# Rescheduling the first layer norm's statistics and one softmax normalisation group within the batch step, on VectorE and GpSimd

A Trainium2 kernel in raw Bass, reviewed for correctness before it was run.

## The reference

~~~python
import numpy as np
import jax
import jax.numpy as jnp
def _softmax(x, axis=-1):
    return jax.nn.softmax(x, axis=axis)
def _gelu(x):
    return jax.nn.gelu(x, approximate=True)
def _silu(x):
    return jax.nn.silu(x)
def _sigmoid(x):
    return jax.nn.sigmoid(x)
def _layernorm(x, axis=-1, eps=1e-05):
    m = jnp.mean(x, axis=axis, keepdims=True)
    v = jnp.var(x, axis=axis, keepdims=True)
    return (x - m) / jnp.sqrt(v + eps)
def _scatter_add(tgt, idx, src, axis=0):
    return tgt.at[idx].add(src)
def _segment_sum(src, seg, n):
    return jax.ops.segment_sum(src, seg, n)
kernel_name = 'mk_seq_preln_d1_jaxref_r4_785af5'
def setup_inputs(seed: int=0):
    np.random.seed(seed)
    _w = jnp.asarray
    def _L0_attn_setup():
        import jax, jax.numpy as jnp
        import numpy as np
        SEQLEN, K, OLDK, HEADS = (512, 256, 256, 16)
        BASE = 10000.0
        def rope(x):
            t = x.shape[1]
            half = K // 2
            theta = 1.0 / BASE ** (jnp.arange(half, dtype=jnp.float32) / half)
            ang = jnp.arange(t, dtype=jnp.float32)[:, None] * theta[None, :]
            cos, sin = (jnp.cos(ang), jnp.sin(ang))
            xr = x.reshape(x.shape[0], t, half, 2)
            xe, xo = (xr[..., 0], xr[..., 1])
            re = xe * cos - xo * sin
            im = xe * sin + xo * cos
            return jnp.stack([re, im], axis=-1).reshape(x.shape)
        key = jax.random.key(seed)
        ks = jax.random.split(key, 5)
        b = 4
        x = jax.random.normal(ks[0], (b, SEQLEN, OLDK), jnp.float32)
        sc_in = 1.0 / np.sqrt(OLDK).astype(np.float32)
        Wq = jax.random.normal(ks[1], (K, OLDK), jnp.float32) * sc_in
        Wk = jax.random.normal(ks[2], (K, OLDK), jnp.float32) * sc_in
        Wv = jax.random.normal(ks[3], (K, OLDK), jnp.float32) * sc_in
        Wu = jax.random.normal(ks[4], (K, K), jnp.float32) * (1.0 / np.sqrt(K).astype(np.float32))
        bu = jnp.zeros((K,), jnp.float32)
        return {'x': x, 'Wq': Wq, 'Wk': Wk, 'Wv': Wv, 'Wu': Wu, 'bu': bu}
    _L0_attn_in = _L0_attn_setup()
    def _L0_ffn_setup():
        import jax, jax.numpy as jnp
        import numpy as np
        DIM = 256
        def _reference_tuple_inner(x, W_r, W_k, W_v, mu_r, mu_k):
            B, T, C = x.shape
            x_prev = jnp.concatenate([jnp.zeros((B, 1, C), x.dtype), x[:, :-1, :]], axis=1)
            xr = mu_r * x + (1.0 - mu_r) * x_prev
            xk = mu_k * x + (1.0 - mu_k) * x_prev
            r = jax.nn.sigmoid(jnp.einsum('btc,dc->btd', xr, W_r))
            k = jnp.einsum('btc,dc->btd', xk, W_k)
            k_act = jnp.square(jax.nn.relu(k))
            out = r * jnp.einsum('btc,dc->btd', k_act, W_v)
            new_state = x[:, -1, :]
            return (out, new_state)
        key = jax.random.key(seed)
        ks = jax.random.split(key, 6)
        B, T, C = (8, 512, DIM)
        x = jax.random.normal(ks[0], (B, T, C), dtype=jnp.float32)
        s = 1.0 / np.sqrt(C)
        W_r = jax.random.uniform(ks[1], (C, C), jnp.float32, -s, s)
        W_k = jax.random.uniform(ks[2], (C, C), jnp.float32, -s, s)
        W_v = jax.random.uniform(ks[3], (C, C), jnp.float32, -s, s)
        mu_r = jax.random.uniform(ks[4], (C,), jnp.float32)
        mu_k = jax.random.uniform(ks[5], (C,), jnp.float32)
        return {'x': x, 'W_r': W_r, 'W_k': W_k, 'W_v': W_v, 'mu_r': mu_r, 'mu_k': mu_k}
    _L0_ffn_in = _L0_ffn_setup()
    _d = {'L0_attn_x': _L0_attn_in['x'], 'L0_attn_Wq': _L0_attn_in['Wq'], 'L0_attn_Wk': _L0_attn_in['Wk'], 'L0_attn_Wv': _L0_attn_in['Wv'], 'L0_attn_Wu': _L0_attn_in['Wu'], 'L0_attn_bu': _L0_attn_in['bu'], 'L0_ffn_W_r': _L0_ffn_in['W_r'], 'L0_ffn_W_k': _L0_ffn_in['W_k'], 'L0_ffn_W_v': _L0_ffn_in['W_v'], 'L0_ffn_mu_r': _L0_ffn_in['mu_r'], 'L0_ffn_mu_k': _L0_ffn_in['mu_k']}
    _x0 = _d['L0_attn_x']
    _d['L0_attn_x'] = jax.random.normal(jax.random.fold_in(jax.random.key(seed), 1), (32, 512, 256), dtype=_x0.dtype)
    del _x0
    return _d
def reference(L0_attn_x, L0_attn_Wq, L0_attn_Wk, L0_attn_Wv, L0_attn_Wu, L0_attn_bu, L0_ffn_W_r, L0_ffn_W_k, L0_ffn_W_v, L0_ffn_mu_r, L0_ffn_mu_k):
    def _L0_attn_ref(x, Wq, Wk, Wv, Wu, bu):
        import jax, jax.numpy as jnp
        import numpy as np
        SEQLEN, K, OLDK, HEADS = (512, 256, 256, 16)
        BASE = 10000.0
        def rope(x):
            t = x.shape[1]
            half = K // 2
            theta = 1.0 / BASE ** (jnp.arange(half, dtype=jnp.float32) / half)
            ang = jnp.arange(t, dtype=jnp.float32)[:, None] * theta[None, :]
            cos, sin = (jnp.cos(ang), jnp.sin(ang))
            xr = x.reshape(x.shape[0], t, half, 2)
            xe, xo = (xr[..., 0], xr[..., 1])
            re = xe * cos - xo * sin
            im = xe * sin + xo * cos
            return jnp.stack([re, im], axis=-1).reshape(x.shape)
        b, t, _ = x.shape
        h = HEADS
        s = K // h
        q = rope(x @ Wq.T)
        k = rope(x @ Wk.T)
        v = x @ Wv.T
        q = q.reshape(b, t, h, s).transpose(0, 2, 1, 3)
        k = k.reshape(b, t, h, s).transpose(0, 2, 1, 3)
        v = v.reshape(b, t, h, s).transpose(0, 2, 1, 3)
        dot = jnp.einsum('bhqd,bhkd->bhqk', q, k) / jnp.sqrt(jnp.float32(s))
        att = jax.nn.softmax(dot, axis=-1)
        out = jnp.einsum('bhqk,bhkd->bhqd', att, v)
        out = out.transpose(0, 2, 1, 3).reshape(b, t, h * s)
        return out @ Wu.T + bu
    def _L0_ffn_ref(x, W_r, W_k, W_v, mu_r, mu_k):
        import jax, jax.numpy as jnp
        import numpy as np
        DIM = 256
        def _reference_tuple_inner(x, W_r, W_k, W_v, mu_r, mu_k):
            B, T, C = x.shape
            x_prev = jnp.concatenate([jnp.zeros((B, 1, C), x.dtype), x[:, :-1, :]], axis=1)
            xr = mu_r * x + (1.0 - mu_r) * x_prev
            xk = mu_k * x + (1.0 - mu_k) * x_prev
            r = jax.nn.sigmoid(jnp.einsum('btc,dc->btd', xr, W_r))
            k = jnp.einsum('btc,dc->btd', xk, W_k)
            k_act = jnp.square(jax.nn.relu(k))
            out = r * jnp.einsum('btc,dc->btd', k_act, W_v)
            new_state = x[:, -1, :]
            return (out, new_state)
        return _reference_tuple_inner(x, W_r, W_k, W_v, mu_r, mu_k)[0]
    x = L0_attn_x
    x = x + _L0_attn_ref(_layernorm(x, axis=-1), L0_attn_Wq, L0_attn_Wk, L0_attn_Wv, L0_attn_Wu, L0_attn_bu)
    x = x + _L0_ffn_ref(_layernorm(x, axis=-1), L0_ffn_W_r, L0_ffn_W_k, L0_ffn_W_v, L0_ffn_mu_r, L0_ffn_mu_k)
    return x
_drawn_inputs = setup_inputs
def setup_inputs(seed=0):
    import zlib
    import numpy as np
    out = dict(_drawn_inputs(seed))
    spreads = {'L0_attn_bu': (0.0, 0.1)}
    factors = {'L0_ffn_W_r': 3.16, 'L0_ffn_mu_r': 6.411}
    for name, (base, spread) in spreads.items():
        noise = np.random.default_rng([zlib.crc32(name.encode()), seed]).standard_normal(out[name].shape)
        drawn = base * np.exp(spread * noise) if base else spread * noise
        out[name] = jnp.asarray(drawn.astype(out[name].dtype))
    for name, factor in factors.items():
        out[name] = (out[name] * factor).astype(out[name].dtype)
    return out
~~~

## The kernel before

This version passed the check below.

Parts that the change does not touch are left out, as marked.

~~~python
from contextlib import ExitStack
import concourse.bass as bass
from concourse import mybir
ALU = mybir.AluOpType
ACT = mybir.ActivationFunctionType
AX = mybir.AxisListType
F32 = mybir.dt.float32
F32R = mybir.dt.float32r
BF16 = mybir.dt.bfloat16
P = 128
B, T, C = 32, 512, 256
H, D = 16, 16
HALF = D // 2
CB = C // P
TC = T // P
GH = 4
NG = H // GH
UNITS = NG * TC
SCORES = UNITS * GH
LEAD = 7
COPIES = 6
SROWS = COPIES * D
MROWS = 3
VW = D + 1
SLOTS = 2
EPS = 1e-5
FIRST, LAST = -3, B + 1
LOOP_FROM, LOOP_PAIRS = 2, 13
CONSTS = 7
LOOP_TO = LOOP_FROM + 2 * LOOP_PAIRS
# ... lines 31 to 45 left out
def layer_kernel(nc, x, wq, wk, wv, wu, bu, w_r, w_k, w_v, mu_r, mu_k, cos_t, sin_t, out):
    scratch = nc.dram_tensor("parts_scratch", [2, 2, 3 * D, H * T], BF16)
    with ExitStack() as ctx:
        def sb(name, shape, dt=F32):
            return ctx.enter_context(nc.sbuf_tensor(name, shape, dt))
        def sem(name):
            return ctx.enter_context(nc.semaphore(name))
        ident = sb("ident", [P, P])
        WEIGHTS = ("q", "k", "v", "u", "r", "fk", "fv")
# ... lines 55 to 70 left out
        mv1 = sb("mv1", [P, TC, 2])
        rs1 = sb("rs1", [P, TC])
        nm1 = sb("nm1", [P, TC])
        ve1 = sb("ve1", [P, TC])
        mean1 = sb("mean1", [P, TC])
        rope_t = sb("rope_t", [P, 2, T])
        rot = sb("rot", [P, 2, 2, T])
# ... lines 78 to 101 left out
        st_ps = ctx.enter_context(nc.psum_tensor("st_ps", [P, 2, T], F32))
        s_ps = ctx.enter_context(nc.psum_tensor("s_ps", [P, 2, T], F32))
        pv_ps = ctx.enter_context(nc.psum_tensor("pv_ps", [P, 2, T], F32))
        d_ps = ctx.enter_context(nc.psum_tensor("d_ps", [P, 2, T], F32))
# ... lines 106 to 120 left out
        max_done, msplit = sem("max_done"), sem("msplit")
        ln1_stat, ln2_stat = sem("ln1_stat"), sem("ln2_stat")
        ln1_scale, ln2_scale = sem("ln1_scale"), sem("ln2_scale")
        norm_step, attn_done = sem("norm_step"), sem("attn_done")
        res_done, gated = sem("res_done"), sem("gated")
# ... lines 126 to 130 left out
        JOBS = [("V", 1, 0, v_done, 2, 1), ("V", 1, 1, v_done, 2, 2), ("M", 0, 1, msplit, 16, 6),
# ... lines 132 to 140 left out
        NUMBER = {(name, n): k for k, (name, _, n, *_) in enumerate(JOBS)}
        BANK = {job: k % 2 for job, k in NUMBER.items()}
        DENSE = ["V0", "V1", "XT", "WU0", "WU1", "Q0", "Q1", "YT", "K0", "K1", "FK0", "FK1", "R0", "R1", "O0", "O1"]
        MAX_T = {1: (0, 1), 5: (0, 2), 9: (0, 3), 13: (1, 0)}
# ... lines 145 to 275 left out
        def _(pool):
# ... lines 277 to 283 left out
            def step(b, par):
                def finish():
                    s = b.plus(-2)
                    if s.active():
                        for n in range(2):
                            pool.wait_ge(gated, s.count(2, n + 1))
                            t = gate[:, 2 * n:2 * n + 2, :]
                            nc.gpsimd.tensor_tensor(t, t, y[par][:, 2 * n:2 * n + 2, :], ALU.add).then_inc(out_done, 1)
                def add_bu():
                    s = b.plus(-1)
                    if s.active():
                        pool.wait_ge(xres_in, s.count(16, 16))
                        nc.gpsimd.tensor_tensor(y[1 - par][:, :, :], y[1 - par][:, :, :],
                                                bu_sb[:, :].rearrange("p (a c) -> p a c", a=1)
                                                .to_broadcast([P, TC, C]), ALU.add).then_inc(bu_added, 1)
                def rope_mults(t, r):
                    s = b.plus(2)
                    if s.active() and not first(s):
                        k = 6 * t + 2 * r
                        pool.wait_ge(qk_done, s.count(4, 2 * t + r + 1))
                        if r == 0:
                            if s.plus(-1).has(2, t + 1):
                                pool.wait_ge(sub2, s.plus(-1).count(2, t + 1))
                            nc.gpsimd.tensor_tensor(rot[:, t, 1, :], rope_t[:, 0, :], sin_sb[:, :],
                                                    ALU.mult).then_inc(rope_step, 1)
                            nc.gpsimd.tensor_tensor(rot[:, t, 0, :], rope_t[:, 0, :], cos_sb[:, :],
                                                    ALU.mult).then_inc(rope_step, 1)
                        else:
                            pool.wait_ge(rope_step, s.count(12, k))
                            nc.gpsimd.tensor_tensor(rope_t[:, 0, :], rope_t[:, 1, :], cos_sb[:, :],
                                                    ALU.mult).then_inc(rope_step, 1)
                            pool.wait_ge(rope_step, s.count(12, k + 1))
                            nc.gpsimd.tensor_tensor(rope_t[:, 1, :], rope_t[:, 1, :], sin_sb[:, :],
                                                    ALU.mult).then_inc(rope_step, 1)
                def rope_sums(t):
                    s = b.plus(2)
                    if s.active() and not first(s):
                        pool.wait_ge(rope_step, s.count(12, 6 * t + 3))
                        nc.gpsimd.tensor_tensor(rot[:, t, 1, :], rot[:, t, 1, :], rope_t[:, 0, :],
                                                ALU.add).then_inc(rope_step, 1)
                        pool.wait_ge(rope_step, s.count(12, 6 * t + 4))
                        nc.gpsimd.tensor_tensor(rot[:, t, 0, :], rot[:, t, 0, :], rope_t[:, 1, :],
                                                ALU.subtract).then_inc(rope_step, 1)
                def rest1(t):
                    s = b.plus(2)
                    if s.active() and not first(s):
                        pool.wait_ge(hi_done, s.count(2, t + 1))
                        nc.gpsimd.tensor_tensor(rot[:, t, :, :], rot[:, t, :, :], parts[:, t, 0, :, :],
                                                ALU.subtract).then_inc(sub1, 1)
                def rest2(s, t):
                    if s.active() and not first(s):
                        pool.wait_ge(lo_done, s.count(2, t + 1))
                        nc.gpsimd.tensor_tensor(parts[:, t, 2, :, :], rot[:, t, :, :], parts[:, t, 1, :, :],
                                                ALU.subtract).then_inc(sub2, 1)
                def difference(o):
                    s = b.plus(-1)
                    if s.active():
                        pool.wait_ge(ynT_done, s.count(2, o + 1))
                        if s.plus(-1).has(2, o + 1):
                            pool.wait_ge(r_lo_done, s.plus(-1).count(2, o + 1))
                        nc.gpsimd.tensor_tensor(xrT[:, o, :], ynT[:, o, 1:T + 1], ynT[:, o, 0:T],
                                                ALU.subtract).then_inc(diff_done, 1)
                def low_r(o):
                    s = b.plus(-1)
                    if s.active():
                        pool.wait_ge(r_hi_done, s.count(2, o + 1))
                        nc.gpsimd.tensor_tensor(r_lo[:, o, :], xrT[:, o, :], r_hi[:, o, :],
                                                ALU.subtract).then_inc(r_lo_done, 1)
                def low_f(k, o):
                    s = b.plus(-1)
                    if s.active():
                        pool.wait_ge(f_hi_done, s.count(4, 2 * k + o + 1))
                        nc.gpsimd.tensor_tensor(f_lo[:, o, :], mixT[:, o, :], f_hi[:, o, :],
                                                ALU.subtract).then_inc(f_lo_done, 1)
                def scales(s, n, stat, scale, ve, mean, rs, nm):
                    if s.active():
                        a, z = 2 * n, 2 * n + 2
                        pool.wait_ge(stat, s.count(6, 3 * n + 3))
                        nc.gpsimd.tensor_tensor(rs[:, a:z], ve[:, a:z], mhalf[:, :], ALU.pow).then_inc(scale, 1)
                        pool.wait_ge(scale, s.count(4, 2 * n + 1))
                        nc.gpsimd.tensor_tensor(nm[:, a:z], mean[:, a:z], rs[:, a:z], ALU.mult).then_inc(scale, 1)
                def square(o):
                    s = b.plus(-1)
                    if s.active():
                        pool.wait_ge(relu_done, s.count(2, o + 1))
                        nc.gpsimd.tensor_tensor(mixT[:, o, :], mixT[:, o, :], mixT[:, o, :], ALU.mult).then_inc(ksq_done, 1)
                finish()
                add_bu()
                rest2(b.plus(1), 1)
                for n in range(2):
                    scales(b.plus(-1), n, ln2_stat, ln2_scale, ve2, mean2, rs2, nm2)
                rope_mults(0, 0)
                rope_mults(0, 1)
                rope_sums(0)
                difference(0)
                difference(1)
                low_f(0, 0)
                low_f(0, 1)
                rope_mults(1, 0)
                low_r(0)
                low_r(1)
                rope_mults(1, 1)
                square(0)
                for n in range(2):
                    scales(b.plus(3), n, ln1_stat, ln1_scale, ve1, mean1, rs1, nm1)
                rest1(0)
                square(1)
                low_f(1, 0)
                low_f(1, 1)
                rope_sums(1)
                rest2(b.plus(2), 0)
                rest1(1)
            step(Seq(FIRST), FIRST % 2)
            for n in range(2):
                pool.wait_ge(const_ok, 2 * n + 1)
                nc.gpsimd.memset(v_ext[n][:, :, :], 1.0).then_inc(const_ok, 1)
                pool.wait_ge(const_ok, 2 * n + 2)
                nc.gpsimd.memset(k_st[n][SROWS:SROWS + MROWS, :, :], 1.0).then_inc(const_ok, 1)
            pool.wait_ge(const_ok, 5)
            nc.gpsimd.memset(ynT[:, :, 0:1], 0.0).then_inc(const_ok, 1)
            pool.wait_ge(const_ok, 6)
            pool.wait_ge(c_in, 16 * CONSTS)
            steps(pool, step, FIRST + 1)
        @block.scalar
        def _(act):
            def step(b, par):
                def v_evac(n):
                    s = b.plus(1)
                    if s.active():
                        act.wait_ge(v_ready, s.count(2, n + 1))
                        if b.plus(-1).has(UNITS, UNITS):
                            act.wait_ge(pv_done, b.plus(-1).count(UNITS, UNITS))
                        nc.scalar.activation(
                            v_ext[1 - par][:, 2 * n:2 * n + 2, 0:H * VW].rearrange("p c (h d) -> p c h d", h=H)[:, :, :, 0:D],
                            d_ps[:, BANK["V", n], :].rearrange("p (c h d) -> p c h d", c=2, h=H), ACT.Copy).then_inc(v_done, 1)
                def xT_evac(n):
                    s = b.plus(2)
                    if s.active():
                        act.wait_ge(xT_ready, s.count(2, n + 1))
                        if s.plus(-1).has(2, 2):
                            act.wait_ge(v_ready, s.plus(-1).count(2, 2))
                        nc.scalar.activation(xnT_hi[:, n, :], d_ps[:, BANK["XT", n], :], ACT.Copy).then_inc(xnT_done, 1)
                def yT_evac(n):
                    s = b.plus(-1)
                    if s.active():
                        act.wait_ge(yT_ready, s.count(2, n + 1))
                        if s.plus(-1).has(4, 4):
                            act.wait_ge(shift_done, s.plus(-1).count(4, 4))
                        nc.scalar.activation(ynT[:, n, 1:T + 1], d_ps[:, BANK["YT", n], :], ACT.Copy).then_inc(ynT_done, 1)
                def norm1(n):
                    s = b.plus(3)
                    if s.active():
                        act.wait_ge(ln1_scale, s.count(4, 2 * n + 2))
                        for c in (2 * n, 2 * n + 1):
                            nc.scalar.activation(xn[:, c, :], xn[:, c, :], ACT.Identity, scale=rs1[:, c:c + 1],
                                                 bias=nm1[:, c:c + 1]).then_inc(xn_done, 1)
                def norm2(n):
                    s = b.plus(-1)
                    if s.active():
                        act.wait_ge(ln2_scale, s.count(4, 2 * n + 2))
                        if s.plus(-1).has(4, 4):
                            act.wait_ge(f_lo_done, s.plus(-1).count(4, 4))
                        for c in (2 * n, 2 * n + 1):
                            nc.scalar.activation(yn[:, c, :], y[1 - par][:, c, :], ACT.Identity, scale=rs2[:, c:c + 1],
                                                 bias=nm2[:, c:c + 1]).then_inc(yn_done, 1)
                def qk_evac(t, r):
                    s = b.plus(2)
                    if s.active():
                        act.wait_ge(qk_ready, s.count(4, 2 * t + r + 1))
                        if s.has(12, 6 * t):
                            act.wait_ge(rope_step, s.count(12, 6 * t))
                        nc.scalar.activation(rope_t[:, r, :], d_ps[:, BANK["QK"[t], r], :],
                                             ACT.Copy).then_inc(qk_done, 1)
                def high(t):
                    s = b.plus(2)
                    if s.active():
                        act.wait_ge(rope_step, s.count(12, 6 * t + 6))
                        if s.plus(-1).has(32, 32):
                            act.wait_ge(parts_out, s.plus(-1).count(32, 32))
                        nc.scalar.activation(parts[:, t, 0, :, :], rot[:, t, :, :], ACT.Copy).then_inc(hi_done, 1)
                def middle(s, t):
                    if s.active():
                        act.wait_ge(sub1, s.count(2, t + 1))
                        nc.scalar.activation(parts[:, t, 1, :, :], rot[:, t, :, :], ACT.Copy).then_inc(lo_done, 1)
                def relu(n):
                    s = b.plus(-1)
                    if s.active():
                        act.wait_ge(k_ready, s.count(2, n + 1))
                        act.wait_ge(f_lo_done, s.count(4, n + 1))
                        nc.scalar.activation(mixT[:, n, :], d_ps[:, BANK["FK", n], :], ACT.Relu).then_inc(relu_done, 1)
                def high_r(o):
                    s = b.plus(-1)
                    if s.active():
                        act.wait_ge(shift_done, s.count(4, 3 + o))
                        if s.plus(-1).has(2, 2):
                            act.wait_ge(r_ready, s.plus(-1).count(2, 2))
                        nc.scalar.activation(r_hi[:, o, :], xrT[:, o, :], ACT.Copy).then_inc(r_hi_done, 1)
                def high_f(k, o):
                    s = b.plus(-1)
                    if not s.active():
                        return
                    if k == 0:
                        act.wait_ge(shift_done, s.count(4, 1 + o))
                        if s.plus(-1).has(2, 2):
                            act.wait_ge(o_ready, s.plus(-1).count(2, 2))
                    else:
                        act.wait_ge(ksq_done, s.count(2, o + 1))
                        act.wait_ge(k_ready, s.count(2, 2))
                    nc.scalar.activation(f_hi[:, o, :], mixT[:, o, :], ACT.Copy).then_inc(f_hi_done, 1)
                def tanh(n):
                    s = b.plus(-1)
                    if s.active():
# ... lines 496 to 498 left out
                        nc.scalar.activation(gate[:, 2 * n:2 * n + 2, :].rearrange("p c d -> p (c d)"),
                                             d_ps[:, BANK["R", n], :], ACT.Tanh, scale=0.5).then_inc(tanh_done, 1)
                extras = {(0, 3): [(v_evac, 0)], (1, 3): [(v_evac, 1)], (2, 2): [(xT_evac, 0)],
                          (2, 3): [(xT_evac, 1)], (5, 0): [(norm2, 0)], (5, 3): [(qk_evac, 0, 0)],
                          (6, 0): [(norm2, 1)], (6, 3): [(qk_evac, 0, 1)], (7, 2): [(yT_evac, 0)],
# ... lines 504 to 510 left out
                if first(b.plus(2)):
                    extras[15, 3] = [(middle, b.plus(2), 1)]
                elif first(b.plus(1)):
                    del extras[1, 0]
                for u in range(UNITS):
                    for j in range(GH):
                        if b.active():
# ... lines 518 to 522 left out
                            nc.scalar.activation(probs[:, u % SLOTS, j, :], st_ps[:, n % 2, :], ACT.Exp,
                                                 scale=float(D) ** -0.5).then_inc(exp_done, 1)
                        for f, *args in extras.get((u, j), []):
                            f(*args)
            steps(act, step)
        @block.vector
        def _(dve):
# ... lines 530 to 554 left out
            def step(b, par):
# ... lines 556 to 561 left out
                def split_max(s, g, half):
# ... lines 563 to 573 left out
                    else:
# ... lines 575 to 577 left out
                        nc.vector.tensor_tensor(mparts[:, 2, :], mres[:, :], mparts[:, 1, :],
                                                ALU.subtract).then_inc(msplit, 1)
                def normalise(s, g, stage):
                    if not s.active():
                        return
# ... lines 583 to 598 left out
                            dve.wait_ge(attn_in, s.count(64 * NG, 64 * g))
                        nc.vector.transpose(attn[:, :], sums[:, :]).then_inc(attn_done, 1)
                def residual(n):
                    s = b.plus(-1)
                    if not s.active():
                        return
                    if n == 0:
                        dve.wait_ge(bu_added, s.count(1, 1))
                    dve.wait_ge(wu_ready, s.count(2, n + 1))
                    t = y[1 - par][:, 2 * n:2 * n + 2, :].rearrange("p c d -> p (c d)")
                    nc.vector.tensor_tensor(t, d_ps[:, BANK["WU", n], :], t, ALU.add).then_inc(res_done, 1)
                def layer_stats(s, n, stage, done, src, stats, mv, ve, nm, used):
                    a, z = 2 * n, 2 * n + 2
                    chunks, per, k = range(a, z), 6, 3 * n
                    if stage == 0:
                        for c in chunks:
                            ins = nc.vector.bn_stats(stats[:, c, :], src[:, c, :])
                        ins.then_inc(done, 1)
                        return
                    dve.wait_ge(done, s.count(per, k + 1))
                    dve.sem_inc(dve_passed, 1)
                    for c in chunks:
                        ins = nc.vector.bn_aggr(mv[:, c, :], stats[:, c, :])
                    ins.then_inc(done, 1)
                    dve.wait_ge(done, s.count(per, k + 2))
                    if s.plus(-1).has(4, 4):
                        dve.wait_ge(used, s.plus(-1).count(4, 4))
                    nc.vector.tensor_scalar(ve[:, a:z], mv[:, a:z, 1], EPS, None, ALU.add)
                    nc.vector.tensor_scalar(nm[:, a:z], mv[:, a:z, 0], -1.0, None, ALU.mult).then_inc(done, 1)
                def stats1_of(n, stage):
                    s = b.plus(3)
                    if s.active():
                        if stage == 0:
                            dve.wait_ge(x_in, s.count(16, 16))
                        layer_stats(s, n, stage, ln1_stat, xn, stats1, mv1, ve1, mean1, xn_done)
                def stats2_of(n, stage):
                    s = b.plus(-1)
                    if s.active():
                        if stage == 0:
                            dve.wait_ge(res_done, s.count(2, n + 1))
                        layer_stats(s, n, stage, ln2_stat, y[1 - par], stats2, mv2, ve2, mean2, yn_done)
                def split_xnT(n):
                    s = b.plus(2)
                    if s.active():
                        dve.wait_ge(xnT_done, s.count(2, n + 1))
                        nc.vector.tensor_tensor(xnT_lo[:, n, :], d_ps[:, BANK["XT", n], :], xnT_hi[:, n, :],
                                                ALU.subtract).then_inc(xnT_split, 1)
                def shift(n, o):
                    s = b.plus(-1)
                    if not s.active():
                        return
                    if n == 1:
                        dve.wait_ge(diff_done, s.count(2, o + 1))
                        dve.wait_ge(yT_ready, s.count(2, 2))
                    dst = (xrT, mixT)[n]
                    nc.vector.scalar_tensor_tensor(out=dst[:, o, :], in0=xrT[:, o, :], in1=ynT[:, o, 0:T],
                                                   scalar=mu_sb[:, n, o:o + 1], op0=ALU.mult,
                                                   op1=ALU.add).then_inc(shift_done, 1)
                def gate_v(s, n):
                    if s.active():
                        dve.wait_ge(o_ready, s.count(2, n + 1))
                        dve.wait_ge(tanh_done, s.count(2, n + 1))
                        t = gate[:, 2 * n:2 * n + 2, :].rearrange("p c d -> p (c d)")
                        nc.vector.scalar_tensor_tensor(out=t, in0=t, scalar=1.0, in1=d_ps[:, BANK["O", n], :],
                                                       op0=ALU.add, op1=ALU.mult).then_inc(gated, 1)
                def first_rope(t):
                    if not first(b.plus(2)):
                        return
                    k = 6 * t
                    dve.wait_ge(qk_done, 2 * t + 1)
                    nc.vector.tensor_tensor(rot[:, t, 1, :], rope_t[:, 0, :], sin_sb[:, :], ALU.mult).then_inc(rope_step, 1)
                    nc.vector.tensor_tensor(rot[:, t, 0, :], rope_t[:, 0, :], cos_sb[:, :], ALU.mult).then_inc(rope_step, 1)
                    dve.wait_ge(rope_step, k + 2)
                    dve.wait_ge(qk_done, 2 * t + 2)
                    nc.vector.tensor_tensor(rope_t[:, 0, :], rope_t[:, 1, :], cos_sb[:, :], ALU.mult).then_inc(rope_step, 1)
                    dve.wait_ge(rope_step, k + 3)
                    nc.vector.tensor_tensor(rope_t[:, 1, :], rope_t[:, 1, :], sin_sb[:, :], ALU.mult).then_inc(rope_step, 1)
                    nc.vector.tensor_tensor(rot[:, t, 1, :], rot[:, t, 1, :], rope_t[:, 0, :], ALU.add).then_inc(rope_step, 1)
                    dve.wait_ge(rope_step, k + 4)
                    nc.vector.tensor_tensor(rot[:, t, 0, :], rot[:, t, 0, :], rope_t[:, 1, :],
                                            ALU.subtract).then_inc(rope_step, 1)
                def first_rest(t, part):
                    if not first(b.plus(2)):
                        return
                    if part == 0:
                        dve.wait_ge(hi_done, t + 1)
                        nc.vector.tensor_tensor(rot[:, t, :, :], rot[:, t, :, :], parts[:, t, 0, :, :],
                                                ALU.subtract).then_inc(sub1, 1)
                    else:
                        dve.wait_ge(lo_done, t + 1)
                        nc.vector.tensor_tensor(parts[:, t, 2, :, :], rot[:, t, :, :], parts[:, t, 1, :, :],
                                                ALU.subtract).then_inc(sub2, 1)
                prev, nxt = b.plus(-1), b.plus(1)
                extras = {(1, 0): [(normalise, prev, 3, 0)], (1, 1): [(normalise, prev, 3, 1)],
                          (1, 2): [(normalise, prev, 3, 2)],
                          (2, 0): [(split_max, b, 1, 0)], (2, 1): [(split_max, b, 1, 1)],
                          (2, 3): [(split_xnT, 0)], (3, 0): [(split_xnT, 1)], (3, 3): [(residual, 0)],
                          (4, 0): [(stats2_of, 0, 0)], (4, 1): [(stats2_of, 0, 1)],
                          (4, 3): [(residual, 1)], (5, 0): [(stats2_of, 1, 0)], (5, 1): [(stats2_of, 1, 1)],
                          (6, 0): [(split_max, b, 2, 0)], (6, 1): [(split_max, b, 2, 1)],
                          (7, 1): [(stats1_of, 0, 0)], (7, 3): [(stats1_of, 0, 1)],
                          (5, 3): [(normalise, b, 0, 0)], (6, 2): [(normalise, b, 0, 1)],
                          (6, 3): [(normalise, b, 0, 2)],
                          (8, 3): [(shift, 1, 0)], (9, 0): [(shift, 1, 1)],
                          (9, 2): [(shift, 0, 0)], (9, 3): [(shift, 0, 1)],
                          (10, 0): [(split_max, b, 3, 0)], (10, 1): [(split_max, b, 3, 1)],
                          (11, 0): [(stats1_of, 1, 0)], (11, 2): [(stats1_of, 1, 1)],
                          (12, 0): [(normalise, b, 1, 0)], (12, 1): [(normalise, b, 1, 1)],
                          (12, 2): [(normalise, b, 1, 2)],
                          (13, 0): [(normalise, b, 2, 0)], (13, 1): [(normalise, b, 2, 1)],
                          (13, 2): [(normalise, b, 2, 2)],
                          (14, 0): [(split_max, nxt, 0, 0)], (14, 1): [(split_max, nxt, 0, 1)],
                          (14, 3): [(gate_v, prev, 0)], (15, 3): [(gate_v, prev, 1)]}
                if first(b.plus(2)):
                    extras[4, 0] = [(first_rope, 0), (first_rope, 1), (first_rest, 0, 0)]
                    extras[8, 0] = [(first_rest, 0, 1), (first_rest, 1, 0), (first_rest, 1, 1)]
                    extras[7, 3] += extras.pop((11, 0)) + extras.pop((11, 2))
                for u in range(UNITS):
                    for qc in range(TC):
                        row_max(u, qc)
                        for f, *args in extras.get((u, qc), []):
                            f(*args)
            step(Seq(FIRST), FIRST % 2)
            for w in range(4):
                turned_weight(w, WEIGHTS[w])
            dve.wait_ge(c_in, 16 * CONSTS)
            step(Seq(FIRST + 1), (FIRST + 1) % 2)
            for w in range(4, 7):
                turned_weight(w, WEIGHTS[w])
            steps(dve, step, FIRST + 2)
        @block.tensor
        def _(pe):
            pe.wait_ge(ident_ok, 2)
            pe.wait_ge(w_qk_in, 16 * 2)
            for w in range(7):
                if w == 2:
                    pe.wait_ge(w_in, 16 * 5)
                src = probs[:, w // GH, w % GH, :].rearrange("p (o c) -> p o c", o=CB)
                for o in range(CB):
                    for i in range(CB):
                        ins = nc.tensor.transpose(weight_bank(w)[:, (o * CB + i) * P:(o * CB + i + 1) * P],
                                                  src[:, o, i * P:(i + 1) * P], ident[:, :])
                ins.then_inc(wT_ready, 1)
            pe.wait_ge(wT_done, 2)
            def step(b, par):
                def score_T(u, j):
                    if not b.active():
                        return
                    g, c = divmod(u, TC)
                    n, h = GH * u + j, GH * g + j
                    if c == 0 and j == 0:
                        pe.wait_ge(mrow_in, b.count(48 * NG, 48 * (g + 1)))
                    if b.has(SCORES, n - 1):
                        pe.wait_ge(exp_done, b.count(SCORES, n - 1))
                    nc.tensor.matmul(st_ps[:, n % 2, :], k_st[par][0:SROWS + MROWS, h, c * P:(c + 1) * P],
                                     q_st[par][0:SROWS + MROWS, h, :], start=True, stop=True).then_inc(st_ready, 1)
                def score(u, qc):
                    s, h = row_max_at(b, u)
                    if not s.active():
                        return
                    n, half = h * TC + qc, s.add % 2
                    if n == 0:
                        pe.wait_ge(stack_in, s.count(96, 96))
                        if first(s):
                            pe.wait_ge(wT_done, 7)
                    if s.has(SCORES, n - 1):
                        pe.wait_ge(max_done, s.count(SCORES, n - 1))
                    nc.tensor.matmul(s_ps[:, n % 2, :], q_st[half][0:SROWS, h, qc * P:(qc + 1) * P],
                                     k_st[half][0:SROWS, h, :], start=True, stop=True).then_inc(s_ready, 1)
                def values(s, half, u):
                    if not s.active():
                        return
                    g, c = divmod(u, TC)
                    pe.wait_ge(exp_done, s.count(SCORES, GH * (u + 1)))
                    if u == 0:
                        pe.wait_ge(v_done, s.count(2, 2))
                    if c == 0 and s.has(3 * NG, 3 * g - 5):
                        pe.wait_ge(norm_step, s.count(3 * NG, 3 * g - 5))
                    for j in range(GH):
                        h = GH * g + j
                        ins = nc.tensor.matmul(pv_ps[32 * j:32 * j + 32, g % 2, :], v_ext[half][:, c, VW * h:VW * h + 32],
                                               probs[:, u % SLOTS, j, :], start=(c == 0), stop=(c == TC - 1))
                    ins.then_inc(pv_done, 1)
                def open_bank(name, n):
                    free = bank_reader(b, NUMBER[name, n])
                    if free is not None:
                        pe.wait_ge(free[0], free[1])
                    return d_ps[:, BANK[name, n], :]
                def row_max_T(s, g):
                    if not s.active():
                        return
                    pe.wait_ge(max_done, s.count(SCORES, GH * TC * (g + 1)))
                    w = GH * TC
                    bank = open_bank("M", g)
                    nc.tensor.transpose(bank[0:w, 0:P], mx[:, g * w:(g + 1) * w], ident[:, :]).then_inc(mt_ready, 1)
                def turn(s, name, n, src, src_done, done):
                    if not s.active():
                        return
                    bank = open_bank(name, n)
                    pe.wait_ge(src_done, s.count(4, 4))
                    for c in range(TC):
                        ins = nc.tensor.transpose(bank[:, c * P:(c + 1) * P], src[:, c, n * P:(n + 1) * P], ident[:, :])
                    ins.then_inc(done, 1)
                def products(bank, w, x, first, last):
                    for k, (a, z) in enumerate(((0, 0), (0, 1), (1, 0))):
                        ins = nc.tensor.matmul(bank, w[a], x[z], start=first and k == 0, stop=last and k == 2)
                    return ins
                def channel_rows(s, name, n, i, w, src, src_done, per, k, done):
                    if not s.active():
                        return
                    bank = open_bank(name, n) if i == 0 else d_ps[:, BANK[name, n], :]
                    if i == 0:
                        pe.wait_ge(src_done, s.count(per, k))
                    ins = products(bank, [t[:, i, n * P:(n + 1) * P] for t in w], [t[:, i, :] for t in src],
                                   i == 0, i == CB - 1)
                    if i == CB - 1:
                        ins.then_inc(done, 1)
# ... lines 816 to 873 left out
_INS = ["L0_attn_x", "L0_attn_Wq", "L0_attn_Wk", "L0_attn_Wv", "L0_attn_Wu", "L0_attn_bu",
        "L0_ffn_W_r", "L0_ffn_W_k", "L0_ffn_W_v", "L0_ffn_mu_r", "L0_ffn_mu_k"]
def kernel(**inputs):
# ... lines 877 to 886 left out
    for name, a in [(n, inputs[n]) for n in _INS] + list(tables.items()):
        a = np.ascontiguousarray(a)
        arrays[f"in_{name}_dram"] = a
        args.append(nc.dram_tensor(f"in_{name}_dram", a.shape, mybir.dt.from_np(a.dtype), kind="ExternalInput").ap())
    args.append(nc.dram_tensor("out_0_dram", (B, T, C), F32, kind="ExternalOutput").ap())
# ... lines 892 to 895 left out
~~~

## The change

The kernel software-pipelines batches, and each engine runs a hand-placed list of side jobs between its attention steps. This version moves the first layer norm's statistics for the batch three ahead to later slots on VectorE, and brings the normalisation of head group 1 forward to unit 11. On GpSimd, the scale computation for the second half of the chunks moves below the last `low_f` calls, so that the engine does not wait early for statistics that now arrive later. The special start-up step is adapted to the new slot keys.

~~~diff
--- before.py
+++ after.py
@@ -383,14 +383,14 @@
                 low_r(0)
                 low_r(1)
                 rope_mults(1, 1)
                 square(0)
-                for n in range(2):
-                    scales(b.plus(3), n, ln1_stat, ln1_scale, ve1, mean1, rs1, nm1)
+                scales(b.plus(3), 0, ln1_stat, ln1_scale, ve1, mean1, rs1, nm1)
                 rest1(0)
                 square(1)
                 low_f(1, 0)
                 low_f(1, 1)
+                scales(b.plus(3), 1, ln1_stat, ln1_scale, ve1, mean1, rs1, nm1)
                 rope_sums(1)
                 rest2(b.plus(2), 0)
                 rest1(1)
             step(Seq(FIRST), FIRST % 2)
@@ -695,25 +695,25 @@
                           (2, 3): [(split_xnT, 0)], (3, 0): [(split_xnT, 1)], (3, 3): [(residual, 0)],
                           (4, 0): [(stats2_of, 0, 0)], (4, 1): [(stats2_of, 0, 1)],
                           (4, 3): [(residual, 1)], (5, 0): [(stats2_of, 1, 0)], (5, 1): [(stats2_of, 1, 1)],
                           (6, 0): [(split_max, b, 2, 0)], (6, 1): [(split_max, b, 2, 1)],
-                          (7, 1): [(stats1_of, 0, 0)], (7, 3): [(stats1_of, 0, 1)],
+                          (7, 3): [(stats1_of, 0, 0)], (8, 0): [(stats1_of, 0, 1)],
                           (5, 3): [(normalise, b, 0, 0)], (6, 2): [(normalise, b, 0, 1)],
                           (6, 3): [(normalise, b, 0, 2)],
                           (8, 3): [(shift, 1, 0)], (9, 0): [(shift, 1, 1)],
                           (9, 2): [(shift, 0, 0)], (9, 3): [(shift, 0, 1)],
                           (10, 0): [(split_max, b, 3, 0)], (10, 1): [(split_max, b, 3, 1)],
-                          (11, 0): [(stats1_of, 1, 0)], (11, 2): [(stats1_of, 1, 1)],
-                          (12, 0): [(normalise, b, 1, 0)], (12, 1): [(normalise, b, 1, 1)],
-                          (12, 2): [(normalise, b, 1, 2)],
+                          (11, 0): [(normalise, b, 1, 0)], (11, 1): [(normalise, b, 1, 1)],
+                          (11, 2): [(normalise, b, 1, 2)],
+                          (12, 0): [(stats1_of, 1, 0)], (12, 2): [(stats1_of, 1, 1)],
                           (13, 0): [(normalise, b, 2, 0)], (13, 1): [(normalise, b, 2, 1)],
                           (13, 2): [(normalise, b, 2, 2)],
                           (14, 0): [(split_max, nxt, 0, 0)], (14, 1): [(split_max, nxt, 0, 1)],
                           (14, 3): [(gate_v, prev, 0)], (15, 3): [(gate_v, prev, 1)]}
                 if first(b.plus(2)):
                     extras[4, 0] = [(first_rope, 0), (first_rope, 1), (first_rest, 0, 0)]
-                    extras[8, 0] = [(first_rest, 0, 1), (first_rest, 1, 0), (first_rest, 1, 1)]
-                    extras[7, 3] += extras.pop((11, 0)) + extras.pop((11, 2))
+                    extras[8, 0] += [(first_rest, 0, 1), (first_rest, 1, 0), (first_rest, 1, 1)]
+                    extras[7, 3] += extras.pop((12, 0)) + extras.pop((12, 2))
                 for u in range(UNITS):
                     for qc in range(TC):
                         row_max(u, qc)
                         for f, *args in extras.get((u, qc), []):
~~~

## The check

The check is the build for the chip, then a run in the instruction-level simulator with its race detector on. The run must end, and the outputs must be finite and agree with the reference within bounds. The ways it can end:

A. it passes
B. a data race: two accesses to the same memory (SBUF, PSUM or DRAM) that nothing orders, a PSUM bank conflict among them
C. a semaphore race: a wait that different increments can meet, or an increment or clear that is not ordered with a wait and can change what the wait sees
D. deadlock or hang: instructions wait on each other for ever, whether the build finds the cycle, the simulator stops, or the run times out
E. NaN or inf turns up in an output or on the way
F. wrong values: finite, but they differ from the reference by more than the check allows
G. a read of memory that was never written or still holds another tile's data, or an access out of bounds
H. the build refuses the kernel: no space, an operand or instruction that the hardware rules do not allow, or a check of the builder such as low-precision accumulation
I. the chip stops the program with an error

## The review, before the run

The changed jobs communicate through `ln1_stat`, `ln1_scale`, `norm_step`, `attn_done` and `attn_in`, among others. No buffer, shape or dtype changes, so order and counts are what matter.

**`ln1_stat` protocol.** Each batch gives six increments, three per half `n`. Stage 0 gives one, after the `bn_stats` pair. Stage 1 gives two, after `bn_aggr` and after the `tensor_scalar` pair. Stage 1 first executes `dve.wait_ge(done, s.count(per, k + 1))` with `k = 3 * n`. For `n = 1` it therefore needs four increments of this batch, which means all three of half 0 plus its own stage 0. The jobs must run on VectorE in the order (0,0), (0,1), (1,0), (1,1).

**Ordinary steps.** The table now has (7,3) → (0,0), (8,0) → (0,1), (12,0) → (1,0) and (12,2) → (1,1). The order is right. No key is duplicated: the old (11,0)/(11,2) and (12,0)–(12,2) entries are swapped cleanly.

**Start-up step, the place of least trust.** It applies when `first(b.plus(2))`. The absolute counts in `first_rope` show that `first` means batch 0, so this is `step(Seq(FIRST + 1), ...)`, with b = -2. There `s = b.plus(3)` is batch 1, which is active. The code still says `extras[7, 3] += extras.pop((12, 0)) + extras.pop((12, 2))`.

- Before the change, (7,1) held (0,0) and (7,3) held (0,1). Appending half 1 to (7,3) gave the correct order.
- Now (7,3) holds only (0,0), and (0,1) sits at (8,0). The merged order is (7,3): (0,0), (1,0), (1,1), then (8,0): (0,1), followed by the `first_rest` jobs.

With numbers, taking `count(6, k)` as 6·batch + k:

- After step -3, batch 0 has left `ln1_stat` at 6.
- In step -2, (0,0) raises it to 7 and (1,0) raises it to 8.
- (1,1) then waits for 6 + 4 = 10.
- The two missing increments can only come from (0,1), which is behind this wait in the same in-order VectorE stream. No other engine increments `ln1_stat` in the code shown.

VectorE therefore stops for ever. GpSimd's `scales(b.plus(3), 0, ...)` waits for 9 and stops too. ScalarE's `norm1` for batch 1 then lacks `ln1_scale`. VectorE also never reaches `turned_weight` for weights 4 to 6, so TensorE's `pe.wait_ge(wT_done, 7)` cannot pass either.

**The same step, slot (8,0).** Using `+=` rather than `=` is right, because the key now exists and (0,1) is kept. The pops name existing keys, so there is no build-time `KeyError`.

**Step -3.** `b.plus(2)` is batch -1, so the special case does not apply. Batch 0's statistics run in order and complete.

**GpSimd order.** `scales(…, 1, …)` now follows `low_f(1, 1)` and precedes `rope_sums(1)`. Half 0 still comes before half 1, so `ln1_scale` counts stay 1, 2, 3, 4. In steady state its wait is fed by VectorE slot (12,2), and nothing shown before that slot needs `rope_sums(1)`.

**Normalise group 1 at unit 11.** Stages 0, 1 and 2 keep their order, after group 0 (5,3–6,3) and before group 2 (unit 13), so the `norm_step` order is unchanged. Group 1's four units end at u = 7, so `pv_done` can be met.

**`dve_passed`.** The number of increments per ordinary step and their order (stats2 twice, then stats1 twice) are unchanged.

**Races and data.** `ve1`, `mean1`, `rs1` and `nm1` keep their waits on `xn_done` and `ln1_stat`. The stall comes before any output is written, so wrong values cannot show first. No operand or space rule is touched.

Chances: A 2%, B 1%, C 1%, D 94%, E 0.5%, F 0.5%, G 0.5%, H 0.5%, I 0%.

Forecast: D.

## The result

The version deadlocked.

~~~text
DeadlockException: Deadlock detected!
simulate(): machine quiescent with 17 timeline(s) still parked — deadlock:
  core 0 I-1408: parked on SemWait { wait: SyncWait { sync_type: semaphore, id: 146, ant_name: Some("ln1_scale"), wait_mode: sem_ge_imm, wait_value: Some(6), wait_reg: None }, receive_overhead_ns: 8 }
  core 0 I-1409: parked on DeviceAcquire { device: Engine { engine: Activation, component: WAIT_STAGE }, role: OTHER, parts: DeviceParts { mask: 65535, mode: 0 } }
  core 0 I-1411: parked on DeviceAcquire { device: Engine { engine: Activation, component: WAIT_STAGE }, role: OTHER, parts: DeviceParts { mask: 65535, mode: 0 } }
  core 0 I-1413: parked on DeviceAcquire { device: Engine { engine: Activation, component: WAIT_STAGE }, role: OTHER, parts: DeviceParts { mask: 65535, mode: 0 } }
  core 0 I-1414: parked on DeviceAcquire { device: Engine { engine: Activation, component: WAIT_STAGE }, role: OTHER, parts: DeviceParts { mask: 65535, mode: 0 } }
  core 0 I-1416: parked on DeviceAcquire { device: Engine { engine: Activation, component: WAIT_STAGE }, role: OTHER, parts: DeviceParts { mask: 65535, mode: 0 } }
  core 0 I-1418: parked on DeviceAcquire { device: Engine { engine: Activation, component: WAIT_STAGE }, role: OTHER, parts: DeviceParts { mask: 65535, mode: 0 } }
  core 0 I-1420: parked on DeviceAcquire { device: Engine { engine: Activation, component: WAIT_STAGE }, role: OTHER, parts: DeviceParts { mask: 65535, mode: 0 } }
  core 0 I-1422: parked on DeviceAcquire { device: Engine { engine: Activation, component: WAIT_STAGE }, role: OTHER, parts: DeviceParts { mask: 65535, mode: 0 } }
  core 0 I-3701: parked on SemWait { wait: SyncWait { sync_type: semaphore, id: 144, ant_name: Some("ln1_stat"), wait_mode: sem_ge_imm, wait_value: Some(10), wait_reg: None }, receive_overhead_ns: 11 }
  core 0 I-6483: parked on SemWait { wait: SyncWait { sync_type: semaphore, id: 130, ant_name: Some("v_done"), wait_mode: sem_ge_imm, wait_value: Some(2), wait_reg: None }, receive_overhead_ns: 12 }
  core 0 I-681: parked on SemWait { wait: SyncWait { sync_type: semaphore, id: 144, ant_name: Some("ln1_stat"), wait_mode: sem_ge_imm, wait_value: Some(9), wait_reg: None }, receive_overhead_ns: 35 }
  core 0 I-683: parked on DeviceAcquire { device: Engine { engine: Pool, component: WAIT_STAGE }, role: OTHER, parts: DeviceParts { mask: 65535, mode: 0 } }
  core 0 I-685: parked on DeviceAcquire { device: Engine { engine: Pool, component: WAIT_STAGE }, role: OTHER, parts: DeviceParts { mask: 65535, mode: 0 } }
[cut]
~~~

## The repair

A later version passed the same check. Against the failing version:

~~~diff
--- before.py
+++ after.py
@@ -705,20 +705,20 @@
                           (11, 0): [(normalise, b, 1, 0)], (11, 1): [(normalise, b, 1, 1)],
                           (11, 2): [(normalise, b, 1, 2)],
                           (12, 0): [(stats1_of, 1, 0)], (12, 2): [(stats1_of, 1, 1)],
                           (13, 0): [(normalise, b, 2, 0)], (13, 1): [(normalise, b, 2, 1)],
                           (13, 2): [(normalise, b, 2, 2)],
                           (14, 0): [(split_max, nxt, 0, 0)], (14, 1): [(split_max, nxt, 0, 1)],
                           (14, 3): [(gate_v, prev, 0)], (15, 3): [(gate_v, prev, 1)]}
                 if first(b.plus(2)):
                     extras[4, 0] = [(first_rope, 0), (first_rope, 1), (first_rest, 0, 0)]
-                    extras[8, 0] += [(first_rest, 0, 1), (first_rest, 1, 0), (first_rest, 1, 1)]
-                    extras[7, 3] += extras.pop((12, 0)) + extras.pop((12, 2))
+                    extras[7, 3] += extras.pop((8, 0)) + extras.pop((12, 0)) + extras.pop((12, 2))
+                    extras[8, 0] = [(first_rest, 0, 1), (first_rest, 1, 0), (first_rest, 1, 1)]
                 for u in range(UNITS):
                     for qc in range(TC):
                         row_max(u, qc)
                         for f, *args in extras.get((u, qc), []):
                             f(*args)
             step(Seq(FIRST), FIRST % 2)
             for w in range(4):
                 turned_weight(w, WEIGHTS[w])
             dve.wait_ge(c_in, 16 * CONSTS)
~~~

## Why

**The fault.** The fault lies in the start-up adaptation in `step` on VectorE:

`extras[8, 0] += [(first_rest, 0, 1), (first_rest, 1, 0), (first_rest, 1, 1)]`
`extras[7, 3] += extras.pop((12, 0)) + extras.pop((12, 2))`

The change moved half 0's two stages from (7,1) and (7,3) to (7,3) and (8,0). The second line still appends half 1 to (7,3), which used to be the slot of half 0's last stage and is now the slot of its first. The special case holds in the step with b = -2, where `b.plus(3)` is batch 1. VectorE's order there is:

1. (7,3): (0,0), (1,0), (1,1)
2. (8,0): (0,1), then the `first_rest` jobs

**The arithmetic.** Each batch adds six to `ln1_stat`, so batch 0 leaves it at 6. Stage (0,0) makes it 7 and (1,0) makes it 8. Stage (1,1) has `k = 3 * n` = 3 and runs `dve.wait_ge(done, s.count(per, k + 1))`, a wait for 6 + 4 = 10. The two missing increments belong to (0,1). In code order the waiter is at (7,3) and the holder at (8,0), later in the same instruction stream, so VectorE waits for itself.

**The tool's lines.**
- I-3701, `ln1_stat` at 10, is this wait.
- I-681, `ln1_stat` at 9, is GpSimd's `scales` for half 0 of batch 1: 6 + 3.
- I-1408, `ln1_scale` at 6, is ScalarE's `norm1(0)` for batch 1: 4 + 2. It waits for that `scales`.
- I-6483, `v_done` at 2, needs both `v_evac` calls of batch 0. These belong to the step b = -1, which ScalarE cannot reach. In the code shown only TensorE waits on `v_done`.

The `WAIT_STAGE` lines are later instructions queued behind those of ScalarE and GpSimd.

**The repair.** `extras[7, 3] += extras.pop((8, 0)) + extras.pop((12, 0)) + extras.pop((12, 2))` puts all four stages into one slot in the order (0,0), (0,1), (1,0), (1,1). The increment to 7 then stands ahead of the wait for 7 in (0,1), (0,1) brings the counter to 9, and the increment to 10 stands ahead of the wait for 10 in (1,1). That is a cure: the increments now precede the wait in program order, and no wait was weakened.

The line that sets `extras[8, 0] = [...]` follows from it. The pop has emptied the slot, so the `first_rest` jobs get it by plain assignment. This must come after the pop, or the pop would take those jobs along.

**What has nothing to do with it.** The repaired version keeps GpSimd's later `scales(b.plus(3), 1, ...)`, group 1 of `normalise` at unit 11, and the ordinary `stats1_of` slots. With them it passed, so none of them deadlocks by itself. The slot move matters only because the merge line depends on it.

**Not settled.** The definitions of `count` and `first` are left out, but the values 10, 9 and 6 agree with the reading used here. Whether I-6483 is the wait in `values` or a bank wait from `open_bank` is open, and the list is cut before all 17 timelines.

## On a chip

It would hang on a chip too: the waiting instruction and the increments it needs lie in one VectorE stream, in the wrong order. The Trainium skill's page "PSUM — Partial Sum Buffer" calls VectorE's queue strict FIFO, and its page "Debugging Trainium Hangs" gives unsatisfiable semaphore waits as a cause of hangs. No run on a chip is shown.

## The review in hindsight

The review was right. Two steps decided it: it first fixed the order that `layer_stats` requires from `k = 3 * n`, then rebuilt the dictionary for the one step that edits it instead of stopping at the ordinary table. That gave "(7,3): (0,0), (1,0), (1,1), then (8,0): (0,1)" and the wait for 10, which the tool printed. Its 9 for GpSimd was printed as well.

The aftermath left out one link. For TensorE it named `pe.wait_ge(wT_done, 7)` as unable to pass. The parked wait in the dump is `v_done` at 2, which by the code shown is TensorE's. The review followed ScalarE's stall only as far as `norm1` and did not carry it on to `v_evac` in the next step. The claim about `wT_done` is still sound, since `turned_weight` for weights 4 to 6 comes after the stuck step, and the forecast did not depend on it.

## What to carry to other kernels

When jobs move in a slot table, recompute every later edit of that table (`pop`, `+=`, overwrite) for the special steps, because such edits rely on which job sits under which key. Write out the final order for each special step and count the semaphore through it. An absolute wait on a counter that starts at zero and that no engine but the waiting in-order one raises can be met only if increments adding up to its value stand earlier in that stream.
